# Reordered macro schedule, seven one-hot tables and a single-row output layer in the hand-synchronised DLRM tower kernel

A Trainium2 kernel in raw Bass, reviewed for correctness before it was run.

## The reference

~~~python
import numpy as np
import jax
import jax.numpy as jnp
def _softmax(x, axis=-1):
    return jax.nn.softmax(x, axis=axis)
def _gelu(x):
    return jax.nn.gelu(x, approximate=True)
def _silu(x):
    return jax.nn.silu(x)
def _sigmoid(x):
    return jax.nn.sigmoid(x)
def _layernorm(x, axis=-1, eps=1e-05):
    m = jnp.mean(x, axis=axis, keepdims=True)
    v = jnp.var(x, axis=axis, keepdims=True)
    return (x - m) / jnp.sqrt(v + eps)
def _scatter_add(tgt, idx, src, axis=0):
    return tgt.at[idx].add(src)
def _segment_sum(src, seg, n):
    return jax.ops.segment_sum(src, seg, n)
kernel_name = 'mk_dlrm_tower_d1_rec_r8_c4142b'
def setup_inputs(seed: int=0):
    np.random.seed(seed)
    _w = jnp.asarray
    def _rec_inputs():
        import jax
        import jax.numpy as jnp
        _tk = jax.random.key(seed)
        dense_ctx = jax.random.normal(jax.random.fold_in(_tk, 190), (2048, 16), jnp.float32)
        ids = jnp.stack([jax.random.randint(jax.random.fold_in(_tk, 200 + f), (2048,), 0, v, jnp.int32) for f, v in enumerate([1250, 1250, 125000, 1250, 1000, 1000, 12500, 1250, 1000, 12500, 1000, 1000, 12500, 1250, 1250, 1250, 12500, 1000, 12500, 12500, 1000, 12500, 1250, 1000, 1000, 1000, 12500])], axis=1)
        tbl_0 = 0.05 * jax.random.normal(jax.random.fold_in(_tk, 500 + 0), (1250, 128), jnp.float32)
        tbl_1 = 0.05 * jax.random.normal(jax.random.fold_in(_tk, 500 + 1), (1250, 128), jnp.float32)
        tbl_2 = 0.05 * jax.random.normal(jax.random.fold_in(_tk, 500 + 2), (125000, 128), jnp.float32)
        tbl_3 = 0.05 * jax.random.normal(jax.random.fold_in(_tk, 500 + 3), (1250, 128), jnp.float32)
        tbl_4 = 0.05 * jax.random.normal(jax.random.fold_in(_tk, 500 + 4), (1000, 128), jnp.float32)
        tbl_5 = 0.05 * jax.random.normal(jax.random.fold_in(_tk, 500 + 5), (1000, 128), jnp.float32)
        tbl_6 = 0.05 * jax.random.normal(jax.random.fold_in(_tk, 500 + 6), (12500, 128), jnp.float32)
        tbl_7 = 0.05 * jax.random.normal(jax.random.fold_in(_tk, 500 + 7), (1250, 128), jnp.float32)
        tbl_8 = 0.05 * jax.random.normal(jax.random.fold_in(_tk, 500 + 8), (1000, 128), jnp.float32)
        tbl_9 = 0.05 * jax.random.normal(jax.random.fold_in(_tk, 500 + 9), (12500, 128), jnp.float32)
        tbl_10 = 0.05 * jax.random.normal(jax.random.fold_in(_tk, 500 + 10), (1000, 128), jnp.float32)
        tbl_11 = 0.05 * jax.random.normal(jax.random.fold_in(_tk, 500 + 11), (1000, 128), jnp.float32)
        tbl_12 = 0.05 * jax.random.normal(jax.random.fold_in(_tk, 500 + 12), (12500, 128), jnp.float32)
        tbl_13 = 0.05 * jax.random.normal(jax.random.fold_in(_tk, 500 + 13), (1250, 128), jnp.float32)
        tbl_14 = 0.05 * jax.random.normal(jax.random.fold_in(_tk, 500 + 14), (1250, 128), jnp.float32)
        tbl_15 = 0.05 * jax.random.normal(jax.random.fold_in(_tk, 500 + 15), (1250, 128), jnp.float32)
        tbl_16 = 0.05 * jax.random.normal(jax.random.fold_in(_tk, 500 + 16), (12500, 128), jnp.float32)
        tbl_17 = 0.05 * jax.random.normal(jax.random.fold_in(_tk, 500 + 17), (1000, 128), jnp.float32)
        tbl_18 = 0.05 * jax.random.normal(jax.random.fold_in(_tk, 500 + 18), (12500, 128), jnp.float32)
        tbl_19 = 0.05 * jax.random.normal(jax.random.fold_in(_tk, 500 + 19), (12500, 128), jnp.float32)
        tbl_20 = 0.05 * jax.random.normal(jax.random.fold_in(_tk, 500 + 20), (1000, 128), jnp.float32)
        tbl_21 = 0.05 * jax.random.normal(jax.random.fold_in(_tk, 500 + 21), (12500, 128), jnp.float32)
        tbl_22 = 0.05 * jax.random.normal(jax.random.fold_in(_tk, 500 + 22), (1250, 128), jnp.float32)
        tbl_23 = 0.05 * jax.random.normal(jax.random.fold_in(_tk, 500 + 23), (1000, 128), jnp.float32)
        tbl_24 = 0.05 * jax.random.normal(jax.random.fold_in(_tk, 500 + 24), (1000, 128), jnp.float32)
        tbl_25 = 0.05 * jax.random.normal(jax.random.fold_in(_tk, 500 + 25), (1000, 128), jnp.float32)
        tbl_26 = 0.05 * jax.random.normal(jax.random.fold_in(_tk, 500 + 26), (12500, 128), jnp.float32)
        _rk = jax.random.fold_in(_tk, 7)
        W_top1 = 0.0521996 * jax.random.normal(jax.random.fold_in(_tk, 801), (367, 512), jnp.float32)
        W_top2 = 0.0441942 * jax.random.normal(jax.random.fold_in(_tk, 802), (512, 256), jnp.float32)
        W_top3 = 0.0625 * jax.random.normal(jax.random.fold_in(_tk, 803), (256, 1), jnp.float32)
        b_top1 = jnp.zeros((512,), jnp.float32)
        b_top2 = jnp.zeros((256,), jnp.float32)
        return (dense_ctx, ids, tbl_0, tbl_1, tbl_2, tbl_3, tbl_4, tbl_5, tbl_6, tbl_7, tbl_8, tbl_9, tbl_10, tbl_11, tbl_12, tbl_13, tbl_14, tbl_15, tbl_16, tbl_17, tbl_18, tbl_19, tbl_20, tbl_21, tbl_22, tbl_23, tbl_24, tbl_25, tbl_26, W_top1, b_top1, W_top2, b_top2, W_top3)
    dense_ctx, ids, tbl_0, tbl_1, tbl_2, tbl_3, tbl_4, tbl_5, tbl_6, tbl_7, tbl_8, tbl_9, tbl_10, tbl_11, tbl_12, tbl_13, tbl_14, tbl_15, tbl_16, tbl_17, tbl_18, tbl_19, tbl_20, tbl_21, tbl_22, tbl_23, tbl_24, tbl_25, tbl_26, W_top1, b_top1, W_top2, b_top2, W_top3 = _rec_inputs()
    def _L0_rec_setup():
        import jax, jax.numpy as jnp
        import numpy as np
        def _tri_indices(num_feas):
            return np.array([i * num_feas + j for j in range(1, num_feas) for i in range(j)], dtype=np.int32)
        key = jax.random.key(seed)
        batch, num_feas, embed_dim = (2048, 27, 128)
        inputs = jax.random.normal(key, (batch, num_feas, embed_dim), dtype=jnp.float32)
        return {'inputs': inputs, 'num_feas': num_feas}
    _L0_rec_all = _L0_rec_setup()
    _L0_rec_in = {k: v for k, v in _L0_rec_all.items() if k in ()}
    del _L0_rec_all
    return {'dense_ctx': dense_ctx, 'ids': ids, 'tbl_0': tbl_0, 'tbl_1': tbl_1, 'tbl_2': tbl_2, 'tbl_3': tbl_3, 'tbl_4': tbl_4, 'tbl_5': tbl_5, 'tbl_6': tbl_6, 'tbl_7': tbl_7, 'tbl_8': tbl_8, 'tbl_9': tbl_9, 'tbl_10': tbl_10, 'tbl_11': tbl_11, 'tbl_12': tbl_12, 'tbl_13': tbl_13, 'tbl_14': tbl_14, 'tbl_15': tbl_15, 'tbl_16': tbl_16, 'tbl_17': tbl_17, 'tbl_18': tbl_18, 'tbl_19': tbl_19, 'tbl_20': tbl_20, 'tbl_21': tbl_21, 'tbl_22': tbl_22, 'tbl_23': tbl_23, 'tbl_24': tbl_24, 'tbl_25': tbl_25, 'tbl_26': tbl_26, 'W_top1': W_top1, 'b_top1': b_top1, 'W_top2': W_top2, 'b_top2': b_top2, 'W_top3': W_top3}
def reference(dense_ctx, ids, tbl_0, tbl_1, tbl_2, tbl_3, tbl_4, tbl_5, tbl_6, tbl_7, tbl_8, tbl_9, tbl_10, tbl_11, tbl_12, tbl_13, tbl_14, tbl_15, tbl_16, tbl_17, tbl_18, tbl_19, tbl_20, tbl_21, tbl_22, tbl_23, tbl_24, tbl_25, tbl_26, W_top1, b_top1, W_top2, b_top2, W_top3):
    import jax
    import jax.numpy as jnp
    def _L0_rec_ref(inputs, num_feas):
        import jax, jax.numpy as jnp
        import numpy as np
        def _tri_indices(num_feas):
            return np.array([i * num_feas + j for j in range(1, num_feas) for i in range(j)], dtype=np.int32)
        dot = jnp.einsum('bnd,bmd->bnm', inputs, inputs)
        idx = jnp.asarray(_tri_indices(num_feas))
        flat = dot.reshape(inputs.shape[0], num_feas * num_feas)
        return flat[:, idx]
    e = jnp.stack([tbl_0[ids[:, 0]], tbl_1[ids[:, 1]], tbl_2[ids[:, 2]], tbl_3[ids[:, 3]], tbl_4[ids[:, 4]], tbl_5[ids[:, 5]], tbl_6[ids[:, 6]], tbl_7[ids[:, 7]], tbl_8[ids[:, 8]], tbl_9[ids[:, 9]], tbl_10[ids[:, 10]], tbl_11[ids[:, 11]], tbl_12[ids[:, 12]], tbl_13[ids[:, 13]], tbl_14[ids[:, 14]], tbl_15[ids[:, 15]], tbl_16[ids[:, 16]], tbl_17[ids[:, 17]], tbl_18[ids[:, 18]], tbl_19[ids[:, 19]], tbl_20[ids[:, 20]], tbl_21[ids[:, 21]], tbl_22[ids[:, 22]], tbl_23[ids[:, 23]], tbl_24[ids[:, 24]], tbl_25[ids[:, 25]], tbl_26[ids[:, 26]]], axis=1)
    z = _L0_rec_ref(e, 27)
    z = z.reshape(z.shape[0], -1)
    h = jnp.concatenate([z, dense_ctx], axis=1)
    h = jnp.maximum(h @ W_top1 + b_top1, 0.0)
    h = jnp.maximum(h @ W_top2 + b_top2, 0.0)
    y = h @ W_top3
    return y
_drawn_inputs = setup_inputs
def setup_inputs(seed=0):
    import zlib
    import numpy as np
    out = dict(_drawn_inputs(seed))
    spreads = {'b_top1': (0.0, 0.1), 'b_top2': (0.0, 0.1)}
    factors = {}
    for name, (base, spread) in spreads.items():
        noise = np.random.default_rng([zlib.crc32(name.encode()), seed]).standard_normal(out[name].shape)
        drawn = base * np.exp(spread * noise) if base else spread * noise
        out[name] = jnp.asarray(drawn.astype(out[name].dtype))
    for name, factor in factors.items():
        out[name] = (out[name] * factor).astype(out[name].dtype)
    return out
~~~

## The kernel before

This version passed the check below.

~~~python
import concourse.bass as bass
from concourse import mybir
from contextlib import ExitStack
import numpy as np
P = 128
FEATURES = 27
DIM = 128
DENSE = 16
HALVES = 2
MACRO = HALVES * P
N_ONE_HOT = 8
def feature_order(table_rows):
    smallest = sorted(range(len(table_rows)), key=lambda f: (table_rows[f], f))[:N_ONE_HOT]
    one_hot = sorted(smallest)
    return [f for f in range(len(table_rows)) if f not in one_hot], one_hot
def pair_rows(order):
    rows = []
    for j in range(1, len(order)):
        for i in range(j):
            lo, hi = min(order[i], order[j]), max(order[i], order[j])
            rows.append(hi * (hi - 1) // 2 + lo)
    return rows
def build(nc, dense, ids, ids_t, tables, w1, b1, w2, b2, w3, out):
    f32, f32r, i32 = mybir.dt.float32, mybir.dt.float32r, mybir.dt.int32
    ALU, ACT = mybir.AluOpType, mybir.ActivationFunctionType
    batch = ids.shape[0]
    MACROS = batch // MACRO
    gathered, one_hot = feature_order([t.shape[0] for t in tables])
    NG, NO = len(gathered), len(one_hot)
    CHUNKS = 8
    ROWS_P = tables[one_hot[0]].shape[0] // CHUNKS
    HID1, HID2 = w2.shape
    NI = FEATURES - 1
    BLOCK = 32
    NJ = FEATURES - 1
    QUADS = P // 4
    BANK = 512
    QB = BANK // (4 * NJ)
    GB = QUADS // QB
    PAIRS = FEATURES * NJ // 2
    K1 = PAIRS + DENSE + 1
    KC = -(-K1 // P)
    K_LAST = K1 - (KC - 1) * P
    N1, N2 = HID1 // P, HID2 // P
    XP, GP, OHR = 4, 2, 8
    TB = -(-NG // 4)
    UPM = 2 * TB + NO
    GPM = 2 * GB
    GROUPS = [(k, min(2, NO - k)) for k in range(0, NO, 2)]
    STEPS = [(k, n, c) for k, n in GROUPS for c in range(CHUNKS)]
    OPM = len(STEPS)
    HEAD = OHR
    STAGES = 4
    assert GPM % GP == 0 and OPM % OHR == 0 and QUADS % QB == 0 and QUADS == BLOCK
    ctx = ExitStack()
    with ctx:
        def sb(name, shape, dt=f32):
            return ctx.enter_context(nc.sbuf_tensor(name, shape, dt))
        def sem(name):
            return ctx.enter_context(nc.semaphore(name))
        ident = sb("ident", [P, P])
        first_row = sb("first_row", [P, 1])
        table_hi = [sb(f"table_hi{k}", [P, CHUNKS, DIM], f32r) for k in range(NO)]
        table_lo = [sb(f"table_lo{k}", [P, CHUNKS, DIM], f32r) for k in range(NO)]
        index = [sb(f"index{h}", [P, FEATURES], i32) for h in range(HALVES)]
        rows = [sb(f"rows{h}", [P, NG * DIM]) for h in range(HALVES)]
        id_rows = sb("id_rows", [P, NO, MACRO], i32)
        id_steps = sb("id_steps", [P, NO, MACRO])
        hot = [sb(f"hot{s}", [P, 2, MACRO], f32r) for s in range(OHR)]
        emb = [sb(f"emb{h}", [P, QUADS, 4, FEATURES]) for h in range(HALVES)]
        wide = sb("wide", [P, 4, NJ, QUADS])
        gram = sb("gram", [P, NJ, QUADS])
        byj = sb("byj", [P, HALVES, NJ, BLOCK])
        free = [wide[:, :, :, :].rearrange("p s j q -> p (s j q)")[:, i * CHUNKS * DIM:(i + 1) * CHUNKS * DIM]
                for i in range(STAGES - 1)]
        free += [byj[:, :, :, :].rearrange("p h j i -> p (h j i)")[:, 0:CHUNKS * DIM]]
        stage = [f.rearrange("p (c d) -> p c d", c=CHUNKS) for f in free]
        feats = sb("feats", [P, HALVES, K1])
        feats_t = sb("feats_t", [P, KC, MACRO])
        w1_sb = sb("w1_sb", [P, KC, HID1])
        w2_sb = sb("w2_sb", [P, N1, HID2])
        b2_sb = sb("b2_sb", [P, N2])
        w3_sb = sb("w3_sb", [P, N2])
        h1 = sb("h1", [P, N1, MACRO])
        h2 = sb("h2", [P, N2, MACRO])
        y = sb("y", [P, HALVES])
        look = [ctx.enter_context(nc.psum_tensor(f"look{i}", [P, BANK], f32)) for i in range(XP)]
        prod = [ctx.enter_context(nc.psum_tensor(f"prod{i}", [P, BANK], f32)) for i in range(GP)]
        mlp = [ctx.enter_context(nc.psum_tensor(f"mlp{i}", [P, BANK], f32)) for i in range(2)]
        zeroed = sem("zeroed")
        consts_made = sem("consts_made")
        pads_set = sem("pads_set")
        weights_in = sem("weights_in")
        stage_in = [sem(f"stage_in{s}") for s in range(STAGES)]
        hi_made = sem("hi_made")
        lo_made = sem("lo_made")
        index_in = [sem(f"index_in{h}") for h in range(HALVES)]
        gather_open = sem("gather_open")
        rows_in = [sem(f"rows_in{h}") for h in range(HALVES)]
        ids_in = sem("ids_in")
        steps_made = sem("steps_made")
        hot_made = sem("hot_made")
        hot_used = sem("hot_used")
        turned_rows = sem("turned_rows")
        look_read = sem("look_read")
        prod_full = sem("prod_full")
        prod_read = sem("prod_read")
        blocks_in = sem("blocks_in")
        blocks_turned = sem("blocks_turned")
        pairs_packed = sem("pairs_packed")
        dense_in = sem("dense_in")
        turned_full = sem("turned_full")
        turned_read = sem("turned_read")
        l1_full, l1_read = sem("l1_full"), sem("l1_read")
        l2_full, l2_read = sem("l2_full"), sem("l2_read")
        l3_full, l3_read = sem("l3_full"), sem("l3_read")
        y_out = sem("y_out")
        N_WEIGHTS = KC + 4
        block = ctx.enter_context(nc.Block())
        def is_first(m):
            return isinstance(m, int) and m == 0
        def over_macros(engine, body, peeled=2):
            for m in range(peeled):
                body(m)
            with engine.Fori(peeled, MACROS) as m:
                body(m)
        @block.sync
        def _(sp):
            def load_index(m, h):
                if not is_first(m):
                    sp.wait_ge(rows_in[h], m * (16 * NG))
                sp.dma_start(index[h][:, :], ids[bass.ds(m * MACRO + h * P, P), :]).then_inc(index_in[h], 16)
            def load_ids(m):
                if not is_first(m):
                    sp.wait_ge(steps_made, m)
                src = ids_t[bass.ds(m, 1), :, :]
                sp.dma_start(id_rows[0:ROWS_P, :, :], src.broadcast_to([ROWS_P, NO, MACRO])).then_inc(ids_in, 16)
            def load_stage(k):
                if k >= STAGES:
                    sp.wait_ge(lo_made, k - STAGES + 1)
                sp.dma_start(stage[k % STAGES][0:ROWS_P, :, :],
                             tables[one_hot[k]].rearrange("(p c) d -> p c d", c=CHUNKS)
                             ).then_inc(stage_in[k % STAGES], 16)
            def load_weights():
                for c in range(KC):
                    n = P if c < KC - 1 else K_LAST - 1
                    sp.dma_start(w1_sb[0:n, c, :], w1[c * P:c * P + n, :]).then_inc(weights_in, 16)
                sp.dma_start(w1_sb[K_LAST - 1:K_LAST, KC - 1, :], b1).then_inc(weights_in, 16)
                sp.dma_start(w2_sb[:, :, :], w2.rearrange("(c p) n -> p c n", p=P)).then_inc(weights_in, 16)
                sp.dma_start(b2_sb[:, :], b2).then_inc(weights_in, 16)
                sp.dma_start(w3_sb[:, :], w3).then_inc(weights_in, 16)
            def move_blocks(m, h):
                sp.wait_ge(prod_read, m * GPM + (h + 1) * GB)
                for s in range(4):
                    sp.dma_start(gram[BLOCK * s:BLOCK * s + NI, :, :].rearrange("p j q -> p (j q)"),
                                 wide[FEATURES * s:FEATURES * s + NI, s, :, :].rearrange("p j q -> p (j q)")
                                 ).then_inc(blocks_in, 16)
            def store_y(m):
                sp.wait_ge(l3_read, m + 1)
                sp.dma_start(out[bass.ds(m * MACRO, MACRO), :].rearrange("(h p) o -> p (h o)", p=P),
                             y[:, :], allow_slow_non_contiguous=True).then_inc(y_out, 16)
            def macro(m, last=False):
                if not last:
                    load_index(m + 1, 0)
                    load_ids(m + 1)
                    load_index(m + 1, 1)
                if not isinstance(m, int) or m >= 2:
                    store_y(m - 2)
                if is_first(m):
                    sp.wait_ge(pads_set, 2)
                move_blocks(m, 0)
                move_blocks(m, 1)
            load_index(0, 0)
            load_stage(0)
            load_ids(0)
            load_stage(1)
            load_index(0, 1)
            for k in range(2, NO):
                load_stage(k)
            load_weights()
            for m in range(2):
                macro(m)
            with sp.Fori(2, MACROS - 1) as m:
                macro(m)
            macro(MACROS - 1, last=True)
            store_y(MACROS - 2)
            store_y(MACROS - 1)
            sp.wait_ge(y_out, 16 * MACROS)
        @block.gpsimd
        def _(pool):
            nc.gpsimd.memset(ident[:, :], 0.0).then_inc(zeroed, 1)
            nc.gpsimd.iota(first_row[:, :], pattern=[[0, 1]], base=0, channel_multiplier=CHUNKS,
                           allow_small_or_imprecise_dtypes=True).then_inc(consts_made, 1)
            pool.wait_ge(zeroed, 1)
            nc.gpsimd.affine_select(out=ident[:, :], in_=ident[:, :], compare_op=ALU.not_equal, fill=1.0,
                                    base=0, pattern=[[-1, P]], channel_multiplier=1).then_inc(consts_made, 1)
            def gather_macro(m):
                for h in range(HALVES):
                    pool.wait_ge(index_in[h], m * 16 + 16)
                    if not is_first(m):
                        pool.wait_ge(turned_rows, (m - 1) * (2 * TB) + (h + 1) * TB)
                    pool.sem_inc(gather_open, 1)
                    for g, f in enumerate(gathered):
                        nc.gpsimd.indirect_dma_start(
                            out=rows[h][:, g * DIM:(g + 1) * DIM], out_offset=None, in_=tables[f],
                            in_offset=bass.IndirectOffsetOnAxis(ap=index[h][:, f:f + 1], axis=0),
                        ).then_inc(rows_in[h], 16)
            over_macros(pool, gather_macro)
        @block.tensor
        def _(pe):
            pe.wait_ge(consts_made, 2)
            def open_look(m, u):
                before = u - XP if u >= XP else max(x for x in range(UPM) if x % XP == u) - UPM
                if not (is_first(m) and before < 0):
                    pe.wait_ge(look_read, m * UPM + (before + 1))
                return look[u % XP]
            def turn_rows(m, h, u):
                pe.wait_ge(rows_in[h], m * (16 * NG) + 16 * NG)
                for t in range(TB):
                    bank = open_look(m, u + t)
                    n = min(4, NG - 4 * t)
                    for g in range(n):
                        at = (4 * t + g) * DIM
                        last = nc.tensor.transpose(bank[:, g * P:(g + 1) * P], rows[h][:, at:at + DIM], ident[:, :])
                    last.then_inc(turned_rows, 1)
            def look_up(m, u):
                for x, (k, n, c) in enumerate(STEPS):
                    if c == 0:
                        bank = [open_look(m, u + k + i) for i in range(n)]
                        if is_first(m):
                            pe.wait_ge(lo_made, k + n)
                    pe.wait_ge(hot_made, m * OPM + (x + 1))
                    for i in range(n):
                        seen = hot[x % OHR][0:ROWS_P, i, :]
                        nc.tensor.matmul(bank[i][:, 0:MACRO], table_hi[k + i][0:ROWS_P, c, :], seen,
                                         start=(c == 0), stop=False)
                        last = nc.tensor.matmul(bank[i][:, 0:MACRO], table_lo[k + i][0:ROWS_P, c, :], seen,
                                                start=False, stop=(c == CHUNKS - 1))
                    last.then_inc(hot_used, 1)
            def products(m, h, first_bank, last_bank):
                for b in range(first_bank, last_bank):
                    g = h * GB + b
                    if not (is_first(m) and g < GP):
                        pe.wait_ge(prod_read, m * GPM + (g - GP + 1))
                    for i in range(QB):
                        q = b * QB + i
                        last = nc.tensor.matmul(prod[g % GP][0:4 * FEATURES, i * 4 * NJ:(i + 1) * 4 * NJ],
                                                emb[h][:, q, :, :].rearrange("d s f -> d (s f)"),
                                                emb[h][:, q, :, 1:FEATURES],
                                                start=True, stop=True)
                    last.then_inc(prod_full, 1)
            def turn_feats(m):
                pe.wait_ge(pairs_packed, m)
                pe.wait_ge(dense_in, m * 16)
                for c in range(KC):
                    if c == 2 and not (isinstance(m, int) and m == 1):
                        pe.wait_ge(l3_read, m - 1)
                    n = min(P, K1 - c * P)
                    for h in range(HALVES):
                        at = (c % 2) * MACRO + h * P
                        last = nc.tensor.transpose(mlp[c // 2][0:n, at:at + P], feats[:, h, c * P:c * P + n], ident[:, :])
                    if c % 2 == 1 or c == KC - 1:
                        last.then_inc(turned_full, 1)
            def layer1(m):
                pe.wait_ge(turned_read, m * 2)
                for n in range(N1):
                    bank = mlp[n // 2]
                    for c in range(KC):
                        k = P if c < KC - 1 else K_LAST
                        last = nc.tensor.matmul(bank[:, (n % 2) * MACRO:(n % 2 + 1) * MACRO],
                                                w1_sb[0:k, c, n * P:(n + 1) * P], feats_t[0:k, c, :],
                                                start=(c == 0), stop=(c == KC - 1))
                    if n % 2 == 1:
                        last.then_inc(l1_full, 1)
            def layer2(m):
                pe.wait_ge(l1_read, m * 2)
                for n in range(N2):
                    for c in range(N1):
                        last = nc.tensor.matmul(mlp[0][:, n * MACRO:(n + 1) * MACRO],
                                                w2_sb[:, c, n * P:(n + 1) * P], h1[:, c, :],
                                                start=(c == 0), stop=(c == N1 - 1))
                last.then_inc(l2_full, 1)
            def layer3(m):
                pe.wait_ge(l2_read, m)
                for h in range(HALVES):
                    for c in range(N2):
                        last = nc.tensor.matmul(mlp[1][:, h:h + 1], h2[:, c, h * P:(h + 1) * P], w3_sb[:, c:c + 1],
                                                start=(c == 0), stop=(c == N2 - 1))
                last.then_inc(l3_full, 1)
            def macro(m):
                first = is_first(m)
                if first:
                    look_up(m, 0)
                    turn_rows(m, 0, NO)
                else:
                    turn_rows(m, 0, 0)
                    look_up(m, TB)
                    turn_feats(m)
                turn_rows(m, 1, TB + NO)
                pe.wait_ge(look_read, m * UPM + TB + NO)
                products(m, 0, 0, GB)
                if not first:
                    if isinstance(m, int):
                        pe.wait_ge(weights_in, 16 * N_WEIGHTS)
                    layer1(m)
                pe.wait_ge(look_read, m * UPM + UPM)
                products(m, 1, 0, GB // 2)
                if not first:
                    layer2(m)
                products(m, 1, GB // 2, GB)
                if not first:
                    layer3(m)
            over_macros(pe, macro)
            turn_feats(MACROS)
            layer1(MACROS)
            layer2(MACROS)
            layer3(MACROS)
        @block.scalar
        def _(act):
            def load_dense(m):
                if not is_first(m):
                    act.wait_ge(turned_full, m * 2)
                act.dma_start(feats[:, :, PAIRS:PAIRS + DENSE],
                              dense[bass.ds(m * MACRO, MACRO), :].rearrange("(h p) e -> p h e", p=P)
                              ).then_inc(dense_in, 16)
            load_dense(0)
            def round_tables(k, n):
                for t in range(k, k + n):
                    act.wait_ge(stage_in[t % STAGES], 16 * (t // STAGES + 1))
                    nc.scalar.copy(table_hi[t][0:ROWS_P, :, :], stage[t % STAGES][0:ROWS_P, :, :]).then_inc(hi_made, 1)
            def copy_turned(m, h, u):
                if not is_first(m):
                    act.wait_ge(prod_full, (m - 1) * GPM + (h + 1) * GB)
                for t in range(TB):
                    n = min(4, NG - 4 * t)
                    act.wait_ge(turned_rows, m * (2 * TB) + (h * TB + t + 1))
                    nc.scalar.copy(emb[h][:, :, :, 4 * t:4 * t + n].rearrange("p q s f -> p f s q"),
                                   look[(u + t) % XP][:, 0:n * P].rearrange("p (f s q) -> p f s q", s=4, q=QUADS)
                                   ).then_inc(look_read, 1)
            def pack(j):
                at = j * (j - 1) // 2
                return nc.scalar.copy(feats[:, :, at:at + j], byj[:, :, j - 1, 0:j])
            def pack_some(m, first, last):
                for j in range(first, last):
                    if j == 1:
                        act.wait_ge(blocks_turned, m * 2)
                        if not (isinstance(m, int) and m == 1):
                            act.wait_ge(turned_full, (m - 1) * 2)
                    done = pack(j)
                    if j == NJ:
                        done.then_inc(pairs_packed, 1)
            def copy_looked_up(m, u):
                if not is_first(m):
                    act.wait_ge(prod_full, m * GPM)
                if is_first(m):
                    round_tables(*GROUPS[0])
                for g, (k, n) in enumerate(GROUPS):
                    if is_first(m) and g + 1 < len(GROUPS):
                        round_tables(*GROUPS[g + 1])
                    act.wait_ge(hot_used, m * OPM + (g + 1) * CHUNKS)
                    for i in range(n):
                        src = look[(u + k + i) % XP][:, 0:MACRO].rearrange("p (h s q) -> p h s q", h=HALVES, s=4)
                        for h in range(HALVES):
                            done = nc.scalar.copy(emb[h][:, :, :, NG + k + i].rearrange("p q s -> p s q"), src[:, h, :, :])
                        done.then_inc(look_read, 1)
                    if not is_first(m):
                        per = -(-NJ // len(GROUPS))
                        pack_some(m, 1 + g * per, min(1 + (g + 1) * per, NJ + 1))
            def copy_products(m, h, first_bank, last_bank):
                if first_bank == 0 and not (is_first(m) and h == 0):
                    act.wait_ge(blocks_in, m * (2 * 64) + h * 64)
                for b in range(first_bank, last_bank):
                    g = h * GB + b
                    if b == GB - 1 and not (is_first(m) and h == 0):
                        act.wait_ge(blocks_turned, m * 2 + h)
                    act.wait_ge(prod_full, m * GPM + (g + 1))
                    nc.scalar.copy(wide[0:4 * FEATURES, :, :, b * QB:(b + 1) * QB].rearrange("p s j q -> p q s j"),
                                   prod[g % GP][0:4 * FEATURES, 0:QB * 4 * NJ].rearrange(
                                       "p (q s j) -> p q s j", q=QB, s=4)).then_inc(prod_read, 1)
            def relu1(m):
                for i in range(2):
                    act.wait_ge(l1_full, m * 2 + (i - 1))
                    nc.scalar.activation(h1[:, 2 * i:2 * i + 2, :].rearrange("p n b -> p (n b)"),
                                         mlp[i][:, :], ACT.Relu).then_inc(l1_read, 1)
            def relu2(m):
                act.wait_ge(l2_full, m)
                for n in range(N2):
                    done = nc.scalar.activation(h2[:, n, :], mlp[0][:, n * MACRO:(n + 1) * MACRO], ACT.Relu,
                                                bias=b2_sb[:, n:n + 1])
                done.then_inc(l2_read, 1)
            def macro(m):
                first = is_first(m)
                if first:
                    copy_looked_up(m, 0)
                    copy_turned(m, 0, NO)
                else:
                    copy_turned(m, 0, 0)
                    copy_looked_up(m, TB)
                copy_turned(m, 1, TB + NO)
                copy_products(m, 0, 0, GB)
                if not first:
                    load_dense(m)
                    if isinstance(m, int):
                        act.wait_ge(weights_in, 16 * N_WEIGHTS)
                    relu1(m)
                copy_products(m, 1, 0, GB // 2)
                if not first:
                    relu2(m)
                copy_products(m, 1, GB // 2, GB)
            over_macros(act, macro)
            pack_some(MACROS, 1, NJ + 1)
            relu1(MACROS)
            relu2(MACROS)
        @block.vector
        def _(dve):
            nc.vector.memset(gram[:, :, :], 0.0).then_inc(pads_set, 1)
            nc.vector.memset(feats[:, :, K1 - 1:K1], 1.0).then_inc(pads_set, 1)
            dve.wait_ge(consts_made, 2)
            def make_steps(m):
                dve.wait_ge(ids_in, m * 16 + 16)
                if not is_first(m):
                    dve.wait_ge(hot_made, m * OPM)
                nc.vector.tensor_scalar(id_steps[0:ROWS_P, :, :], id_rows[0:ROWS_P, :, :],
                                        first_row[0:ROWS_P, 0:1], None, ALU.subtract).then_inc(steps_made, 1)
                dve.wait_ge(steps_made, m + 1)
            def make_rest(k, n):
                for t in range(k, k + n):
                    dve.wait_ge(hi_made, t + 1)
                    nc.vector.tensor_tensor(table_lo[t][0:ROWS_P, :, :], stage[t % STAGES][0:ROWS_P, :, :],
                                            table_hi[t][0:ROWS_P, :, :].bitcast(f32),
                                            ALU.subtract).then_inc(lo_made, 1)
            def make_hot(m, first_step, last_step):
                for x in range(first_step, last_step):
                    k, n, c = STEPS[x]
                    if is_first(m) and c == 0:
                        make_rest(k, n)
                    if not (is_first(m) and x < OHR):
                        dve.wait_ge(hot_used, m * OPM + (x - OHR + 1))
                    nc.vector.tensor_scalar(hot[x % OHR][0:ROWS_P, 0:n, :], id_steps[0:ROWS_P, k:k + n, :],
                                            float(c), None, ALU.is_equal).then_inc(hot_made, 1)
            def copy_feats_t(m):
                dve.wait_ge(turned_full, m * 2 - 1)
                nc.vector.tensor_copy(feats_t[:, 0:2, :].rearrange("p c b -> p (c b)"), mlp[0][:, :]).then_inc(turned_read, 1)
                dve.wait_ge(turned_full, m * 2)
                nc.vector.tensor_copy(feats_t[0:K_LAST, 2, :], mlp[1][0:K_LAST, 0:MACRO]).then_inc(turned_read, 1)
            def turn_blocks(m, h):
                dve.wait_ge(blocks_in, m * (2 * 64) + (h + 1) * 64)
                if h == 0 and not is_first(m):
                    dve.wait_ge(pairs_packed, m)
                nc.vector.transpose(byj[:, h, :, :].rearrange("p j i -> p (j i)"),
                                    gram[:, :, :].rearrange("p j q -> p (j q)")).then_inc(blocks_turned, 1)
            def copy_y(m, first):
                if not first:
                    dve.wait_ge(y_out, (m - 2) * 16)
                dve.wait_ge(l3_full, m - 1)
                nc.vector.tensor_copy(y[:, :], mlp[1][:, 0:HALVES]).then_inc(l3_read, 1)
            def macro(m):
                make_steps(m)
                make_hot(m, 0, HEAD)
                if not isinstance(m, int) or m >= 2:
                    copy_y(m, isinstance(m, int))
                if not is_first(m):
                    turn_blocks(m - 1, 1)
                make_hot(m, HEAD, OPM)
                if not is_first(m):
                    copy_feats_t(m)
                turn_blocks(m, 0)
            over_macros(dve, macro, peeled=3)
            copy_y(MACROS, False)
            turn_blocks(MACROS - 1, 1)
            copy_feats_t(MACROS)
            copy_y(MACROS + 1, False)
def kernel(**inputs):
    import concourse.bacc as bacc
    from concourse.bass_utils import run_bass_kernel_spmd
    nc = bacc.Bacc("TRN2", target_bir_lowering=False, num_devices=1)
    arrays = {}
    def give(name, array):
        array = np.ascontiguousarray(array)
        arrays[f"in_{name}"] = array
        return nc.dram_tensor(f"in_{name}", array.shape, mybir.dt.from_np(array.dtype), kind="ExternalInput").ap()
    tables = [np.asarray(inputs[f"tbl_{f}"]) for f in range(FEATURES)]
    gathered, one_hot = feature_order([t.shape[0] for t in tables])
    w1 = np.asarray(inputs["W_top1"])
    pairs = FEATURES * (FEATURES - 1) // 2
    rows = pair_rows(gathered + one_hot) + list(range(pairs, w1.shape[0]))
    ids = np.asarray(inputs["ids"])
    out = nc.dram_tensor("out_0", (ids.shape[0], 1), mybir.dt.float32, kind="ExternalOutput").ap()
    build(nc, give("dense", inputs["dense_ctx"]), give("ids", ids), give("ids_t", ids[:, one_hot].reshape(-1, MACRO, len(one_hot)).transpose(0, 2, 1)),
          [give(f"tbl_{f}", t) for f, t in enumerate(tables)],
          give("w1", w1[rows]), give("b1", np.asarray(inputs["b_top1"]).reshape(1, -1)),
          give("w2", inputs["W_top2"]), give("b2", np.asarray(inputs["b_top2"]).reshape(-1, P).T),
          give("w3", np.asarray(inputs["W_top3"]).reshape(-1, P).T), out)
    return run_bass_kernel_spmd(nc, [arrays], core_ids=[0]).results[0]["out_0"]
~~~

## The change

The change moves one feature from one-hot lookup to indirect gather (seven one-hot, twenty gathered) and gives every macro the same order: look-ups first, then the two halves of turned rows. The MLP of the previous macro is spread through the current one, with layer 2 between the second turn and its products and layer 3 in the middle of those products. Layer 3 now uses `w3_sb` as the stationary operand, so its output is one row of 256 values that is stored contiguously. The last macro is peeled on every engine, and `LAST_MLP_FIRST` selects where its MLP runs.

~~~diff
--- before.py
+++ after.py
@@ -7,9 +7,10 @@
 DIM = 128
 DENSE = 16
 HALVES = 2
 MACRO = HALVES * P
-N_ONE_HOT = 8
+LAST_MLP_FIRST = False
+N_ONE_HOT = 7
 def feature_order(table_rows):
     smallest = sorted(range(len(table_rows)), key=lambda f: (table_rows[f], f))[:N_ONE_HOT]
     one_hot = sorted(smallest)
     return [f for f in range(len(table_rows)) if f not in one_hot], one_hot
@@ -82,9 +83,9 @@
         b2_sb = sb("b2_sb", [P, N2])
         w3_sb = sb("w3_sb", [P, N2])
         h1 = sb("h1", [P, N1, MACRO])
         h2 = sb("h2", [P, N2, MACRO])
-        y = sb("y", [P, HALVES])
+        y_row = sb("y_row", [1, MACRO])
         look = [ctx.enter_context(nc.psum_tensor(f"look{i}", [P, BANK], f32)) for i in range(XP)]
         prod = [ctx.enter_context(nc.psum_tensor(f"prod{i}", [P, BANK], f32)) for i in range(GP)]
         mlp = [ctx.enter_context(nc.psum_tensor(f"mlp{i}", [P, BANK], f32)) for i in range(2)]
         zeroed = sem("zeroed")
@@ -118,13 +119,16 @@
         N_WEIGHTS = KC + 4
         block = ctx.enter_context(nc.Block())
         def is_first(m):
             return isinstance(m, int) and m == 0
-        def over_macros(engine, body, peeled=2):
-            for m in range(peeled):
+        def is_last(m):
+            return isinstance(m, int) and m == MACROS - 1
+        def over_macros(engine, body):
+            body(0)
+            body(1)
+            with engine.Fori(2, MACROS - 1) as m:
                 body(m)
-            with engine.Fori(peeled, MACROS) as m:
-                body(m)
+            body(MACROS - 1)
         @block.sync
         def _(sp):
             def load_index(m, h):
                 if not is_first(m):
@@ -156,21 +160,22 @@
                                  wide[FEATURES * s:FEATURES * s + NI, s, :, :].rearrange("p j q -> p (j q)")
                                  ).then_inc(blocks_in, 16)
             def store_y(m):
                 sp.wait_ge(l3_read, m + 1)
-                sp.dma_start(out[bass.ds(m * MACRO, MACRO), :].rearrange("(h p) o -> p (h o)", p=P),
-                             y[:, :], allow_slow_non_contiguous=True).then_inc(y_out, 16)
+                sp.dma_start(out[bass.ds(m * MACRO, MACRO), :].rearrange("b o -> o b"),
+                             y_row[0:1, :]).then_inc(y_out, 16)
             def macro(m, last=False):
                 if not last:
                     load_index(m + 1, 0)
                     load_ids(m + 1)
                     load_index(m + 1, 1)
-                if not isinstance(m, int) or m >= 2:
-                    store_y(m - 2)
                 if is_first(m):
                     sp.wait_ge(pads_set, 2)
                 move_blocks(m, 0)
-                move_blocks(m, 1)
+                if not last:
+                    if not is_first(m):
+                        store_y(m - 1)
+                    move_blocks(m, 1)
             load_index(0, 0)
             load_stage(0)
             load_ids(0)
             load_stage(1)
@@ -182,9 +187,14 @@
                 macro(m)
             with sp.Fori(2, MACROS - 1) as m:
                 macro(m)
             macro(MACROS - 1, last=True)
-            store_y(MACROS - 2)
+            if LAST_MLP_FIRST:
+                store_y(MACROS - 2)
+                move_blocks(MACROS - 1, 1)
+            else:
+                move_blocks(MACROS - 1, 1)
+                store_y(MACROS - 2)
             store_y(MACROS - 1)
             sp.wait_ge(y_out, 16 * MACROS)
         @block.gpsimd
         def _(pool):
@@ -281,35 +291,39 @@
                                                 start=(c == 0), stop=(c == N1 - 1))
                 last.then_inc(l2_full, 1)
             def layer3(m):
                 pe.wait_ge(l2_read, m)
-                for h in range(HALVES):
-                    for c in range(N2):
-                        last = nc.tensor.matmul(mlp[1][:, h:h + 1], h2[:, c, h * P:(h + 1) * P], w3_sb[:, c:c + 1],
-                                                start=(c == 0), stop=(c == N2 - 1))
+                for c in range(N2):
+                    last = nc.tensor.matmul(mlp[1][0:1, 0:MACRO], w3_sb[:, c:c + 1], h2[:, c, :],
+                                            start=(c == 0), stop=(c == N2 - 1))
                 last.then_inc(l3_full, 1)
             def macro(m):
                 first = is_first(m)
-                if first:
-                    look_up(m, 0)
-                    turn_rows(m, 0, NO)
-                else:
-                    turn_rows(m, 0, 0)
-                    look_up(m, TB)
+                look_up(m, 0)
+                turn_rows(m, 0, NO)
+                if not first:
                     turn_feats(m)
-                turn_rows(m, 1, TB + NO)
-                pe.wait_ge(look_read, m * UPM + TB + NO)
+                pe.wait_ge(look_read, m * UPM + NO + TB)
                 products(m, 0, 0, GB)
                 if not first:
                     if isinstance(m, int):
                         pe.wait_ge(weights_in, 16 * N_WEIGHTS)
-                    layer1(m)
+                    if not is_last(m) or LAST_MLP_FIRST:
+                        layer1(m)
+                if is_last(m) and LAST_MLP_FIRST:
+                    layer2(m)
+                    layer3(m)
+                turn_rows(m, 1, NO + TB)
+                if not first and not is_last(m):
+                    layer2(m)
                 pe.wait_ge(look_read, m * UPM + UPM)
                 products(m, 1, 0, GB // 2)
-                if not first:
+                if not first and not is_last(m):
+                    layer3(m)
+                products(m, 1, GB // 2, GB)
+                if is_last(m) and not LAST_MLP_FIRST:
+                    layer1(m)
                     layer2(m)
-                products(m, 1, GB // 2, GB)
-                if not first:
                     layer3(m)
             over_macros(pe, macro)
             turn_feats(MACROS)
             layer1(MACROS)
@@ -362,10 +376,10 @@
                         src = look[(u + k + i) % XP][:, 0:MACRO].rearrange("p (h s q) -> p h s q", h=HALVES, s=4)
                         for h in range(HALVES):
                             done = nc.scalar.copy(emb[h][:, :, :, NG + k + i].rearrange("p q s -> p s q"), src[:, h, :, :])
                         done.then_inc(look_read, 1)
-                    if not is_first(m):
-                        per = -(-NJ // len(GROUPS))
+                    if not is_first(m) and g + 1 < len(GROUPS):
+                        per = -(-NJ // (len(GROUPS) - 1))
                         pack_some(m, 1 + g * per, min(1 + (g + 1) * per, NJ + 1))
             def copy_products(m, h, first_bank, last_bank):
                 if first_bank == 0 and not (is_first(m) and h == 0):
                     act.wait_ge(blocks_in, m * (2 * 64) + h * 64)
@@ -389,27 +403,31 @@
                                                 bias=b2_sb[:, n:n + 1])
                 done.then_inc(l2_read, 1)
             def macro(m):
                 first = is_first(m)
-                if first:
-                    copy_looked_up(m, 0)
-                    copy_turned(m, 0, NO)
-                else:
-                    copy_turned(m, 0, 0)
-                    copy_looked_up(m, TB)
-                copy_turned(m, 1, TB + NO)
+                copy_looked_up(m, 0)
+                copy_turned(m, 0, NO)
                 copy_products(m, 0, 0, GB)
                 if not first:
                     load_dense(m)
+                    if not is_last(m) or LAST_MLP_FIRST:
+                        relu1(m)
+                if is_last(m) and LAST_MLP_FIRST:
                     if isinstance(m, int):
                         act.wait_ge(weights_in, 16 * N_WEIGHTS)
+                    relu2(m)
+                copy_turned(m, 1, NO + TB)
+                if not first and not is_last(m):
+                    if isinstance(m, int):
+                        act.wait_ge(weights_in, 16 * N_WEIGHTS)
+                    relu2(m)
+                copy_products(m, 1, 0, GB)
+                if is_last(m) and not LAST_MLP_FIRST:
                     relu1(m)
-                copy_products(m, 1, 0, GB // 2)
-                if not first:
-                    relu2(m)
-                copy_products(m, 1, GB // 2, GB)
             over_macros(act, macro)
             pack_some(MACROS, 1, NJ + 1)
+            if not LAST_MLP_FIRST:
+                relu2(MACROS - 1)
             relu1(MACROS)
             relu2(MACROS)
         @block.vector
         def _(dve):
@@ -448,29 +466,30 @@
                 if h == 0 and not is_first(m):
                     dve.wait_ge(pairs_packed, m)
                 nc.vector.transpose(byj[:, h, :, :].rearrange("p j i -> p (j i)"),
                                     gram[:, :, :].rearrange("p j q -> p (j q)")).then_inc(blocks_turned, 1)
-            def copy_y(m, first):
+            def copy_y(m, first=False):
                 if not first:
-                    dve.wait_ge(y_out, (m - 2) * 16)
-                dve.wait_ge(l3_full, m - 1)
-                nc.vector.tensor_copy(y[:, :], mlp[1][:, 0:HALVES]).then_inc(l3_read, 1)
+                    dve.wait_ge(y_out, m * 16 - 16)
+                dve.wait_ge(l3_full, m)
+                nc.vector.tensor_copy(y_row[0:1, :], mlp[1][0:1, 0:MACRO]).then_inc(l3_read, 1)
             def macro(m):
                 make_steps(m)
                 make_hot(m, 0, HEAD)
-                if not isinstance(m, int) or m >= 2:
-                    copy_y(m, isinstance(m, int))
                 if not is_first(m):
                     turn_blocks(m - 1, 1)
                 make_hot(m, HEAD, OPM)
                 if not is_first(m):
                     copy_feats_t(m)
                 turn_blocks(m, 0)
-            over_macros(dve, macro, peeled=3)
-            copy_y(MACROS, False)
+                if not is_first(m) and (not is_last(m) or LAST_MLP_FIRST):
+                    copy_y(m, isinstance(m, int) and m == 1)
+            over_macros(dve, macro)
             turn_blocks(MACROS - 1, 1)
+            if not LAST_MLP_FIRST:
+                copy_y(MACROS - 1)
             copy_feats_t(MACROS)
-            copy_y(MACROS + 1, False)
+            copy_y(MACROS)
 def kernel(**inputs):
     import concourse.bacc as bacc
     from concourse.bass_utils import run_bass_kernel_spmd
     nc = bacc.Bacc("TRN2", target_bir_lowering=False, num_devices=1)
~~~

## The check

The check is the build for the chip, then a run in the instruction-level simulator with its race detector on. The run must end, and the outputs must be finite and agree with the reference within bounds. The ways it can end:

A. it passes
B. a data race: two accesses to the same memory (SBUF, PSUM or DRAM) that nothing orders, a PSUM bank conflict among them
C. a semaphore race: a wait that different increments can meet, or an increment or clear that is not ordered with a wait and can change what the wait sees
D. deadlock or hang: instructions wait on each other for ever, whether the build finds the cycle, the simulator stops, or the run times out
E. NaN or inf turns up in an output or on the way
F. wrong values: finite, but they differ from the reference by more than the check allows
G. a read of memory that was never written or still holds another tile's data, or an access out of bounds
H. the build refuses the kernel: no space, an operand or instruction that the hardware rules do not allow, or a check of the builder such as low-precision accumulation
I. the chip stops the program with an error

## The review, before the run

Constants: MACROS=8, NO=7, NG=20, TB=5, UPM=17, GB=8, GPM=16. GROUPS is (0,2),(2,2),(4,2),(6,1), so OPM is 32 and the assert holds.

**Look banks.** UPM is now 17, so u=0 reuses the bank of u=16. `open_look` gives before=-1 there and waits for `look_read` >= 17m. For u=1,2,3 it gives -4,-3,-2. PE opens units 0–6, 7–11, 12–16, and ACT reads them in that order with the same `% XP`. Unit 16 needs 17m+13, the first copy of `copy_turned(m, 1, NO + TB)`. ACT reaches that copy after `relu1(m)`, whose `layer1(m)` PE issued earlier. No cycle.

**emb.** `copy_looked_up` waits for `prod_full` >= 16m before any write. PE waits for 17m+12 before half 0 and 17m+17 before half 1. Columns 0–19 and 20–26 cover all 27 features.

**Packing.** `per` = ceil(26/3) = 9 gives ranges 1–9, 10–18 and 19–26, so j=26 is reached in group 2 and `pairs_packed` rises once per macro. `turn_feats(m)` follows on PE.

**mlp banks.** PE order per macro is turn_feats, layer1, layer2, layer3.
- layer1 waits for `turned_read` 2m, layer2 for `l1_read` 2m, layer3 for `l2_read` m.
- The next `turn_feats` rewrites `mlp[0]` after PE has waited on `l2_read`, and `mlp[1]` after `l3_read` >= m-1.
- `copy_y` therefore never meets a PE write to `mlp[1]`.

**y_row.** `copy_y(m)` waits for `y_out` >= 16(m-1), and `store_y(m-1)` waits for `l3_read` >= m. Only one store is in flight, so each wait is met by exactly one set of increments. Stores are 0 in macro 1, 1–5 in the loop, then 6 and 7: eight, matching the final wait of 128. Copies are m=1..6 in macros, then 7 and 8.

**SP order, the least trusted place.** `store_y(m - 1)` now sits between the two `move_blocks`, so SP blocks on DVE's `copy_y(m)`, which needs `layer3(m)`.
- layer3 follows `products(m, 1, 0, GB // 2)`. Bank g=11 needs `prod_read` 16m+10.
- ACT can provide that because `copy_products(m, 1, 0, GB)` waits only for `blocks_in` 128m+64, from `move_blocks(m, 0)`, issued before the store.
- ACT's last bank needs `blocks_turned` 2m+1, which DVE produces before `copy_y(m)`.
- relu2 precedes `copy_products(m, 1, ...)` on ACT, so layer3's wait is met. No cycle.

**Tail.**
- PE runs products(7,1), layer1(7), layer2(7), layer3(7), turn_feats(8). ACT runs relu1(7), `pack_some(8)`, relu2(7).
- The pack needs `blocks_turned` 16, from `turn_blocks(7, 1)`, from `move_blocks(7, 1)`, which waits only for `prod_read` 128.
- SP issues that move before `store_y(6)`, and DVE turns it before `copy_y(7)`.
- `turn_feats(8)` needs `dense_in` 128 (eight loads) and `l3_read` 7. Both arrive.

**h1, h2, feats_t.** Each rewrite waits on a later PE instruction than the last reader: relu1(m) on layer1(m) after layer2(m-1), relu2(m) on layer2(m) after layer3(m-1), `copy_feats_t(m)` on turn_feats(m) after layer1(m-1).

**Staging.** Seven tables use stages 0–3, then 0–2, gated by `lo_made`. ACT first writes `wide` after `hot_used` 32, which follows PE's wait for `lo_made` 7. `byj` is first rewritten by DVE, which has already waited for the ACT read through `hi_made`.

**Weights.** PE waits before layer1(1). ACT's wait precedes relu2(1), the first use of `b2_sb`; relu1 needs none.

**Shapes and numerics.** layer3 has K=128, M=1, N=256 and is `w3.T @ h2`, accumulated over two chunks in one bank. The output view is [1,256] with step 1. With n=1, `hot[...][:, 1]` is neither written nor read. The w1 row permutation and `ids_t` follow `feature_order`. SBUF is about 184 KB per partition, within the roughly 208 KiB that the Trainium skill's SBUF page gives as usable on trn2.

**Counts.** `rows_in` uses 16*NG=320 throughout; `turned_rows` is 10 per macro with half 0 first, as the gather assumes.

Chances: A 91, B 3, C 1, D 2, E 0.5, F 1, G 0.5, H 1, I 0.
Forecast: A

## The result

The version passed the check.

## Which parts matter

Each of these was run through the same check:

- the change without its part at lines 172 to 288 (from `move_blocks(m, 1)`) of the kernel before: deadlocked ("DeadlockException: Deadlock detected! / simulate(): machine quiescent with 17 timeline(s) still parked — deadlock: /   core 0 I-1321: parked on DeviceAcquire { device: Engine { engine: PE, component: WAIT_STAGE }, role: OTHER, parts: DeviceParts { mask: 65535, mode: 0 } }")

## Why

The left-out run decides one point. By line count, the removed part is the in-macro `store_y(m - 1)` before `move_blocks(m, 1)`, the reordered tail and the single-row `layer3`. The removal of the old `store_y(m - 2)` stayed in, so SP had no store until after all its macros.

- On DVE, `copy_y(1)` skips its `y_out` wait. `copy_y(2)`, at the end of the body for m=2, waits for `y_out` >= 16. `make_steps(3)` stands behind it.
- On SP, `load_ids(4)`, in the body for m=3, waits for `steps_made` >= 4. `store_y(6)`, the first store left, stands behind that.

DVE therefore waits for a store that SP reaches only after DVE moves on. The old `layer3` still raised `l3_full` once per call, so it does not explain the stop. The message names a parked PE acquire, not this wait; the cycle is read from the code.

**The store between the two moves.** `store_y(m - 1)` waits for `l3_read` >= m, raised by `copy_y(m)`. That follows `turn_blocks(m, 0)`, which needs from SP no move later than `move_blocks(m, 0)`, issued ahead of the store. It also needs `layer3(m)`, whose `l2_read` comes from `relu2(m)`, ahead of `copy_products(m, 1, 0, GB)` on ACT.

**The last macro.** Here DVE runs `turn_blocks(MACROS - 1, 1)` before `copy_y(MACROS - 1)`. The first waits for `blocks_in` 1024, which includes `move_blocks(7, 1)`. SP issues that move before `store_y(MACROS - 2)`. The slip would be to keep the in-loop order there: the store would wait for `copy_y(7)`, and `copy_y(7)` for a move behind the store. Not run.

**`y_row`.** `dve.wait_ge(y_out, m * 16 - 16)` holds the copy until the previous row is stored. There are eight stores, m=0 to 7, against the final wait for 128.

**`mlp[1]`.** `turn_feats(m)` waits for `l3_read` >= m-1 before its chunk 2, so the previous `copy_y` has read the bank. `layer3(m)` writes it after `layer2(m)` waited for `l1_read` 2m, so both ReLU reads are done.

**`gram` and `wide`.** `move_blocks(m, 1)` waits for `prod_read` 16m+16. The last of those copies waited for `blocks_turned` 2m+1, so the first half has left `gram`. The copy into `wide` waits for `blocks_in` 128m+64.

**Packing.** The guard `g + 1 < len(GROUPS)` drops the last group, and `per` now divides by three: 9, 9 and 8 make 26. The old divisor with the new guard gives 7 per group and stops at j=21. `pairs_packed` would then never rise. Not run.

**Look banks.** With UPM=17 the formula in `open_look` gives unit 16 as the predecessor of unit 0 and units 13 to 15 for units 1 to 3. ACT reads in PE's order, so the counts hold.

**Layout.** `layer3` puts 256 results in partition 0, `copy_y` reads `mlp[1][0:1, 0:MACRO]`, and the output view is [1, 256].

The evidence does not settle the `LAST_MLP_FIRST = True` path, nor whether the schedule is faster. No left-out run tests the packing split, the seven-table choice or the tail order by itself.

## On a chip

No chip run is shown, so the gain of the new order, and its behaviour under real DMA timing, remain open. The DMA page of the Trainium skill warns that with two DMAs in flight on one semaphore an intermediate count may be met early. By the code, the four moves on `blocks_in` are waited for only as a whole set, and each `y_out` store follows the wait for the one before it.

## The review in hindsight

The forecast was right. The deciding steps were "SP order, the least trusted place" and the tail. The first traced the new store through `copy_y`, `layer3`, `relu2` and the first move; the second noticed that SP issues the last move before `store_y(6)`. The left-out run stopped because those in-macro stores were gone. That bears out the review's choice of place, though it does not test the order of store and move.

One gap is real. The SP section starts at the moves and does not follow `load_index(m + 1, 1)` and `load_ids(m + 1)`, which stand ahead of them in SP. The first needs the gather of macro m, half 1, and that needs `turn_rows(m - 1, 1)`, which the change put behind `layer1(m - 1)`. It closes, because `layer1(m - 1)` needs from SP nothing issued after `move_blocks(m - 2, 1)`, but the "No cycle" there was stated without that step.

## What to carry to other kernels

When a store moves in one engine's program, list what the waiting engine does next and check that the store is reached before anything that depends on it. In the left-out run, a one-row buffer whose reuse waits on stores issued only at the end stopped the whole machine. Check the last, peeled trip by itself: when its work is ordered differently on one engine, trace the waits again on every engine that depends on it.
